# A change to a kernel

A Trainium2 kernel in raw Bass. Each change is traced through the code before it is run; then its result is given, and at the end why.

## The inputs

From the reference program:

~~~python
kernel_name = 'mk_rec_standalone_d1_rec_r8_469b24'
~~~

The reference program's inputs, by name, type and shape:

~~~text
r_dense: float32 [2048, 13]
r_sparse: int32 [2048, 26]
L0_rec_embed_tables: float32 [26, 12500, 32]
L0_rec_att_w_w: float32 [32, 8]
L0_rec_att_w_b: float32 [8]
L0_rec_att_d_w: float32 [8, 1]
L0_rec_att_d_b: float32 [1]
L0_rec_fin_w: float32 [45, 1]
L0_rec_fin_b: float32 [1]
~~~

## The kernel

This version passes the check below.

~~~python
from contextlib import ExitStack
import concourse.bass as bass
from concourse import mybir
P = 128
G = 4
COL_TILES = 4
PAIRS_C = 4
PAIRS_G = COL_TILES * PAIRS_C
TILE = P // COL_TILES
GROUPS_B = 8
ROWS_G = P // GROUPS_B
PAIRS_B = GROUPS_B * PAIRS_G
RING = 8
HIDDEN = 6
BATCH = 4
ROWS_SP = 16
SP_FIELD = 21
TILES_SP = (1, 1, 2, 2)
PLACED = 2
SP_PLACE = 20
SP_FIRST = 13
LOOK = (11, 18)
LOOK_TILES = (4, 4)
CHUNKS = 7
CHUNK_ROWS = 14
PART_ROWS = CHUNKS * CHUNK_ROWS
STEPS = (slice(0, 4), slice(4, 7))
STEP_FIRST = 1
SPREAD = (1, 5)
FIRST_FIELDS = 13
def layout(n_fields, n_dense):
    at, cols = 0, {}
    for name, width in (("offset", n_fields), ("w", TILE), ("fin", GROUPS_B * TILE), ("d", 2 * TILE), ("bias_a", 1),
                        ("bias_s", 1), ("dense_w", n_dense), ("fin_b", 1), ("ident", P),
                        ("look_base", 1), ("look_row", CHUNK_ROWS)):
        cols[name] = slice(at, at + width)
        at += width
    return cols, at
def attention_fm(nc, dense, sparse, tables, params, sp_index, out):
    f32, i32 = mybir.dt.float32, mybir.dt.int32
    ALU, ACT, AX = mybir.AluOpType, mybir.ActivationFunctionType, mybir.AxisListType
    B, F = sparse.shape
    V, D = tables.shape[1:]
    N_DENSE = dense.shape[1]
    T = B // P
    QUADS = T // G
    PAIRS = F * (F - 1) // 2
    GROUPS = -(-PAIRS // PAIRS_G)
    BANKS = -(-GROUPS // GROUPS_B)
    FULL = BANKS - 1
    LAST = PAIRS - (GROUPS - 1) * PAIRS_G
    LAST_C = -(-LAST // COL_TILES)
    EARLY_PAIRS = FULL * PAIRS_B
    END_GROUPS = GROUPS - FULL * GROUPS_B
    WIDTH = (GROUPS - 1) * PAIRS_G + LAST_C * COL_TILES
    COPIES = F - 1
    LOOKS = len(LOOK)
    WHOLE = V // PART_ROWS
    REST = V - WHOLE * PART_ROWS
    assert WHOLE == P - 1 and 0 < REST and CHUNK_ROWS * D <= PAIRS_C * P
    LOOKED = [(n, g) for n in range(LOOKS) for g in range(G - LOOK_TILES[n], G)]
    LOOK_STEPS = len(LOOKED) * len(STEPS)
    def tiles_through_look(n):
        return sum(LOOK_TILES[:n + 1])
    def look_step(f):
        step = f - STEP_FIRST
        if 0 <= step < LOOK_STEPS:
            return *LOOKED[step // len(STEPS)], step % len(STEPS)
    def looked_tile(f):
        step = look_step(f - 1)
        if step and step[2] == len(STEPS) - 1:
            return step[:2]
    for n in range(LOOKS):
        assert STEP_FIRST + tiles_through_look(n) * len(STEPS) < LOOK[n]
    assert (LOOK[-1] - 1) * LOOK[-1] // 2 < (GROUPS_B + 2) * PAIRS_G
    def gathers_of(f):
        if f in LOOK:
            return G - LOOK_TILES[LOOK.index(f)]
        return G - PLACED if f == SP_FIELD else G
    PLACED_COLS = slice((G - PLACED) * D, G * D)
    assert FIRST_FIELDS <= SP_FIRST < SP_PLACE < SP_FIELD and len(TILES_SP) == QUADS and max(TILES_SP) <= PLACED
    assert G * D == P and B % (P * G) == 0 and RING < GROUPS and 1 < END_GROUPS
    pieces = []
    for f in range(F):
        a, end = f * (f - 1) // 2, f * (f + 1) // 2
        while a < end:
            b = min(end, (a // PAIRS_G + 1) * PAIRS_G)
            pieces.append((f, a, b))
            a = b
    PIECES = len(pieces)
    def pieces_before_field(f):
        return sum(1 for piece in pieces if piece[0] < f)
    def pieces_through_group(g):
        return sum(1 for piece in pieces if piece[1] < (g + 1) * PAIRS_G)
    def groups_of(f):
        first, end = f * (f - 1) // 2 // PAIRS_G, f * (f + 1) // 2 // PAIRS_G
        return list(range(first, GROUPS if f == F - 1 else end)) if f else []
    batch_ends = [gr for gr in range(GROUPS) if gr == GROUPS - 1 or
                  gr % BATCH == BATCH - 1 and gr < FULL * GROUPS_B or
                  gr == GROUPS - 4]
    assert groups_of(F - 1) == [GROUPS - 3, GROUPS - 2, GROUPS - 1] and groups_of(F - 2) == [GROUPS - 4]
    BATCHES = len(batch_ends)
    def batches_through_group(gr):
        return 1 + sum(1 for end in batch_ends if end < gr)
    def place(gr):
        return gr % BATCH * 2 + gr % GROUPS_B // BATCH
    EARLY_FIELD = 1 + next(f for f in range(F) if FULL * GROUPS_B in groups_of(f))
    assert EARLY_FIELD < F - 1
    def pairs_c(gr):
        return PAIRS_C if gr < GROUPS - 1 else LAST_C
    cols, _ = layout(F, N_DENSE)
    ctx = ExitStack()
    with ctx:
        def sb(name, shape, dt=f32):
            return ctx.enter_context(nc.sbuf_tensor(name, shape, dt))
        def psum(name, shape):
            return ctx.enter_context(nc.psum_tensor(name, shape, f32))
        def sem(name):
            return ctx.enter_context(nc.semaphore(name))
        par = sb("par", [P, params.shape[1]])
        ids = sb("ids", [P, T, F], i32)
        clamped = sb("clamped", [P, T, F])
        wrap = sb("wrap", [P, T, F])
        moved = sb("moved", [P, T, F])
        rows_first = sb("rows_first", [P, G, FIRST_FIELDS], i32)
        rows = sb("rows", [P, T, F], i32)
        emb = sb("emb", [P, F, G * D])
        emb_placed = sb("emb_placed", [P, QUADS, PLACED * D])
        sp_ids = sb("sp_ids", [T, P], i32)
        sp_clamped = sb("sp_clamped", [T, P])
        sp_wrap = sb("sp_wrap", [T, P])
        sp_rows = sb("sp_rows", [T, P], i32)
        look_table = sb("look_table", [P, LOOKS, CHUNKS, CHUNK_ROWS * D])
        look_id = sb("look_id", [P, LOOKS, T])
        look_part = sb("look_part", [P, LOOKS, T])
        look_chunk = sb("look_chunk", [P, LOOKS, T])
        look_i = sb("look_i", [P, LOOKS, T])
        look_now = sb("look_now", [P, LOOKS, G])
        look_mask = sb("look_mask", [P, LOOKS, T, CHUNK_ROWS])
        onehot = sb("onehot", [P, CHUNKS, G * P])
        look_masked = sb("look_masked", [P, D, CHUNK_ROWS])
        emb_t = sb("emb_t", [P, COPIES, P])
        ring = sb("ring", [P, RING, PAIRS_C, COL_TILES, P])
        hidden = sb("hidden", [P, HIDDEN, PAIRS_C * P])
        second_s = sb("second_s", [P, PAIRS_C * P])
        second_f = sb("second_f", [P, PAIRS_C * P])
        score = sb("score", [P, G, WIDTH])
        final = sb("final", [P, G, WIDTH])
        expd = sb("expd", [P, G, PAIRS])
        weighed = sb("weighed", [P, G, PAIRS])
        neg_max = sb("neg_max", [P, G])
        neg_max_early = sb("neg_max_early", [P, G])
        neg_max_late = sb("neg_max_late", [P, G])
        rise = sb("rise", [P, G])
        fade = sb("fade", [P, G])
        early = sb("early", [P, 2, G])
        late = sb("late", [P, 2, G])
        faded = sb("faded", [P, 2, G])
        total = sb("total", [P, 2, G])
        inv = sb("inv", [P, G])
        pooled = sb("pooled", [P, T])
        feats = sb("feats", [P, T, N_DENSE])
        feats_w = sb("feats_w", [P, T, N_DENSE])
        linear = sb("linear", [P, T])
        linear_b = sb("linear_b", [P, T])
        logit = sb("logit", [P, T])
        decay = sb("decay", [P, T])
        decay1 = sb("decay1", [P, T])
        prob = sb("prob", [P, T])
        turned = [psum(f"turned{i}", [P, PAIRS_C * P]) for i in range(2)]
        first = [psum(f"first{i}", [P, PAIRS_C * P]) for i in range(2)]
        sums_s = psum("sums_s", [P, PAIRS_C * P])
        sums_f = psum("sums_f", [P, PAIRS_C * P])
        back_s = psum("back_s", [P, PAIRS_C, P])
        back_f = psum("back_f", [P, PAIRS_C, P])
        looked_rows = back_s[:].rearrange("p c b -> p (c b)")[:, 0:CHUNK_ROWS * D]
        chunk_of = back_f[:].rearrange("p c b -> p (c b)")
        ids_in = sem("ids_in")
        offsets_in = sem("offsets_in")
        par_in = sem("par_in")
        feats_in = sem("feats_in")
        rows_steps = sem("rows_steps")
        rows_first_ready = sem("rows_first_ready")
        rows_ready = sem("rows_ready")
        sp_ids_in = sem("sp_ids_in")
        sp_steps = sem("sp_steps")
        sp_rows_ready = sem("sp_rows_ready")
        sp_gathered = sem("sp_gathered")
        sp_quads_ready = sem("sp_quads_ready")
        placed_gathered = sem("placed_gathered")
        placed = sem("placed")
        gathered = [sem(f"gathered{f}") for f in range(F)]
        transposed = sem("transposed")
        look_table_in = [sem(f"look_table_in{n}") for n in range(len(LOOK))]
        look_table_zero = sem("look_table_zero")
        look_id_steps = sem("look_id_steps")
        look_mask_made = sem("look_mask_made")
        look_now_made = sem("look_now_made")
        chunks_spread = sem("chunks_spread")
        onehot_made = sem("onehot_made")
        looked = sem("looked")
        look_masked_done = sem("look_masked_done")
        look_summed = sem("look_summed")
        emb_copied = sem("emb_copied")
        pieces_done = sem("pieces_done")
        first_done = sem("first_done")
        relu_done = sem("relu_done")
        scores_done = sem("scores_done")
        finals_done = sem("finals_done")
        second_s_done = sem("second_s_done")
        second_f_done = sem("second_f_done")
        second_f_end_done = sem("second_f_end_done")
        back_s_done = sem("back_s_done")
        back_f_done = sem("back_f_done")
        score_done = sem("score_done")
        score_end_done = sem("score_end_done")
        final_done = sem("final_done")
        early_max_done = sem("early_max_done")
        early_exp_done = sem("early_exp_done")
        early_num_done = sem("early_num_done")
        late_max_done = sem("late_max_done")
        max_done = sem("max_done")
        rise_done = sem("rise_done")
        fade_done = sem("fade_done")
        late_exp_done = sem("late_exp_done")
        late_num_done = sem("late_num_done")
        faded_done = sem("faded_done")
        total_done = sem("total_done")
        inv_done = sem("inv_done")
        pooled_done = sem("pooled_done")
        linear_steps = sem("linear_steps")
        logit_done = sem("logit_done")
        decay_done = sem("decay_done")
        decay1_done = sem("decay1_done")
        prob_done = sem("prob_done")
        stored = sem("stored")
        def scores_in_bank(places):
            return back_s[:].rearrange("p c (e g j) -> p e g c j", g=G, j=COL_TILES)[:, places]
        def finals_in_bank(places):
            return back_f[:].rearrange("p c (j e g) -> p e g c j", e=GROUPS_B, g=G)[:, places]
        every = slice(0, GROUPS_B)
        end_whole = slice(0, GROUPS_B, 2)
        end_last = slice(place(GROUPS - 1), place(GROUPS - 1) + 1)
        assert END_GROUPS == BATCH + 1
        def pairs_of(tile, gr, n):
            cut = tile[:, :, gr * PAIRS_G:(gr + n) * PAIRS_G]
            return cut.rearrange("p g (e c j) -> p e g c j", c=PAIRS_C, j=COL_TILES)
        block = ctx.enter_context(nc.Block())
        @block.sync
        def _(sp):
            sp.dma_start(ids[:], sparse.rearrange("(p t) f -> p t f", t=T)).then_inc(ids_in, 16)
            sp.dma_start(feats[:], dense.rearrange("(p t) n -> p t n", t=T)).then_inc(feats_in, 16)
            sp.dma_start(sp_ids[:], sp_index).then_inc(sp_ids_in, 16)
            sp.wait_ge(look_table_zero, 1)
            for n, f in enumerate(LOOK):
                if n:
                    sp.wait_ge(look_table_in[n - 1], 48)
                whole = tables[f, 0:WHOLE * PART_ROWS].rearrange("(p c i) d -> p c (i d)", p=WHOLE, c=CHUNKS)
                most = WHOLE // 16 * 16
                sp.dma_start(look_table[0:most, n], whole[0:most]).then_inc(look_table_in[n], 16)
                sp.dma_start(look_table[most:WHOLE, n], whole[most:]).then_inc(look_table_in[n], 16)
                rest = tables[f:f + 1, WHOLE * PART_ROWS:].rearrange("f i d -> f (i d)")
                sp.dma_start(look_table[WHOLE:, n].rearrange("p c e -> p (c e)")[:, 0:REST * D], rest
                             ).then_inc(look_table_in[n], 16)
            stacked = tables.rearrange("f v d -> (f v) d")
            sp.wait_ge(sp_rows_ready, 1)
            tiles = 0
            for q in range(QUADS):
                for i in range(PLACED - TILES_SP[q], PLACED):
                    t = q * G + G - PLACED + i
                    for p in range(0, P, ROWS_SP):
                        _, at = nc.values_load_multi_w_load_instructions(
                            sp_rows[t:t + 1, p:p + ROWS_SP], engines=(mybir.EngineType.SP,), min_val=0,
                            max_val=F * V - 1, skip_runtime_bounds_check_because="rows are clamped to their table")
                        for k in range(ROWS_SP):
                            sp.dma_start(emb_placed[p + k:p + k + 1, q, i * D:(i + 1) * D],
                                         stacked[bass.ds(at[k], 1), :]).then_inc(sp_gathered, 16)
                    tiles += 1
                    sp.wait_ge(sp_gathered, tiles * P * 16)
                sp.sem_inc(sp_quads_ready, 1)
            sp.wait_ge(prob_done, 1)
            sp.dma_start(out.rearrange("(p t) -> p t", t=T), prob[:]).then_inc(stored, 16)
            sp.wait_ge(stored, 16)
        @block.gpsimd
        def _(pool):
            stacked = tables.rearrange("f v d -> (f v) d")
            pool.wait_ge(rows_first_ready, 1)
            for q in range(QUADS):
                for f in range(F):
                    if q == 0 and f == FIRST_FIELDS:
                        pool.wait_ge(rows_ready, 1)
                    if q == 0 and f == SP_FIRST:
                        for n in range(QUADS):
                            for i in range(PLACED - TILES_SP[n]):
                                t = n * G + G - PLACED + i
                                pool.indirect_dma_start(
                                    emb_placed[:, n, i * D:(i + 1) * D], None, stacked,
                                    bass.IndirectOffsetOnAxis(ap=rows[:, t, SP_FIELD:SP_FIELD + 1], axis=0),
                                ).then_inc(placed_gathered, 16)
                    if q and gathers_of(f):
                        pool.wait_ge(transposed, (q - 1) * F + f + 1)
                    for g in range(gathers_of(f)):
                        if q == 0 and f < FIRST_FIELDS:
                            row = rows_first[:, g, f:f + 1]
                        else:
                            row = rows[:, q * G + g, f:f + 1]
                        pool.indirect_dma_start(
                            emb[:, f, g * D:(g + 1) * D], None, stacked, bass.IndirectOffsetOnAxis(ap=row, axis=0),
                        ).then_inc(gathered[f], 16)
        @block.tensor
        def _(pe):
            ident = par[:, cols["ident"]]
            w = par[:, cols["w"]]
            fin = par[:, cols["fin"]].rearrange("p (e r) -> p e r", e=GROUPS_B)
            d_sel = par[:, cols["d"]].rearrange("p (e r) -> p e r", e=2)
            pe.wait_ge(par_in, 16)
            with pe.Fori(0, QUADS) as q:
                def spread_chunks(n):
                    if n:
                        pe.wait_ge(onehot_made, q * (LOOKS * CHUNKS) + n * CHUNKS)
                    else:
                        pe.wait_ge(look_now_made, q + 1)
                    for g in range(G - LOOK_TILES[n], G):
                        number = look_now[:, n, g:g + 1].broadcast_to((P, P))
                        mm = nc.tensor.matmul(chunk_of[:, g * P:(g + 1) * P], number, ident, start=True, stop=True)
                    mm.then_inc(chunks_spread, 1)
                def look_up(n, g, part):
                    pe.wait_ge(look_table_in[n], 48)
                    pe.wait_ge(onehot_made, q * (LOOKS * CHUNKS) + n * CHUNKS + STEPS[part].stop)
                    if part == 0 and LOOKED.index((n, g)):
                        pe.wait_ge(look_masked_done, q * len(LOOKED) + LOOKED.index((n, g)))
                    for c in range(STEPS[part].start, STEPS[part].stop):
                        mm = nc.tensor.matmul(looked_rows, onehot[:, c, g * P:(g + 1) * P], look_table[:, n, c, :],
                                              start=c == 0, stop=c == CHUNKS - 1)
                    mm.then_inc(looked, 1)
                def beside(f):
                    if f in SPREAD:
                        spread_chunks(SPREAD.index(f))
                    if look_step(f):
                        look_up(*look_step(f))
                def transpose_step(f):
                    if f in LOOK:
                        pe.wait_ge(look_summed, q * len(LOOKED) + tiles_through_look(LOOK.index(f)))
                    if gathers_of(f):
                        pe.wait_ge(gathered[f], (q + 1) * (16 * gathers_of(f)))
                    if f == SP_FIELD:
                        pe.wait_ge(placed, q + 1)
                    if f >= 2:
                        pe.wait_ge(emb_copied, q * COPIES + (f - 1))
                    nc.tensor.transpose(turned[f % 2][:, 0:P], emb[:, f, :], ident).then_inc(transposed, 1)
                def first_products(gr):
                    pe.wait_ge(pieces_done, q * PIECES + pieces_through_group(gr))
                    if gr >= 2:
                        pe.wait_ge(relu_done, q * GROUPS + (gr - 1))
                    n = pairs_c(gr)
                    for j in range(COL_TILES):
                        mm = nc.tensor.matmul(first[gr % 2][j * TILE:(j + 1) * TILE, 0:n * P], w,
                                              ring[:, gr % RING, 0:n, j, :], start=True, stop=True)
                    mm.then_inc(first_done, 1)
                def final_products(gr):
                    n, e = gr // GROUPS_B, gr % GROUPS_B
                    if e == 0 and n:
                        pe.wait_ge(second_f_done, q * FULL + n)
                    row = fin[:, place(gr), :]
                    for j in range(COL_TILES):
                        mm = nc.tensor.matmul(sums_f[j * TILE:(j + 1) * TILE, 0:pairs_c(gr) * P], row,
                                              ring[:, gr % RING, 0:pairs_c(gr), j, :], start=e == 0,
                                              stop=e == GROUPS_B - 1 or gr >= GROUPS - 2, skip_group_check=True)
                    mm.then_inc(finals_done, 1)
                def score_products(batch):
                    first_gr, end = batch_ends[batch - 1] + 1 if batch else 0, batch_ends[batch]
                    n = first_gr // GROUPS_B
                    pe.wait_ge(relu_done, q * GROUPS + (end + 1))
                    if first_gr % GROUPS_B == 0 and n:
                        pe.wait_ge(second_s_done, q * BANKS + n)
                    for gr in range(first_gr, end + 1):
                        tile, half = place(gr) // 2, place(gr) % 2
                        cut = slice(0, pairs_c(gr) * P)
                        mm = nc.tensor.matmul(sums_s[tile * TILE:(tile + 1) * TILE, cut], d_sel[:, half, :],
                                              hidden[:, gr % HIDDEN, cut], start=half == 0,
                                              stop=half == 1 or gr >= FULL * GROUPS_B, skip_group_check=True)
                    mm.then_inc(scores_done, 1)
                def finals_back(n):
                    if n < FULL:
                        pe.wait_ge(second_f_done, q * FULL + (n + 1))
                    else:
                        pe.wait_ge(second_f_end_done, q + 1)
                    if n:
                        pe.wait_ge(final_done, q * BANKS + n)
                    for c in range(PAIRS_C):
                        mm = nc.tensor.transpose(back_f[:, c, :], second_f[:, c * P:(c + 1) * P], ident)
                    mm.then_inc(back_f_done, 1)
                def scores_back(n):
                    pe.wait_ge(second_s_done, q * BANKS + (n + 1))
                    if n:
                        pe.wait_ge(score_done, q * FULL + n)
                    for c in range(PAIRS_C):
                        mm = nc.tensor.transpose(back_s[:, c, :], second_s[:, c * P:(c + 1) * P], ident)
                    mm.then_inc(back_s_done, 1)
                transpose_step(0)
                transpose_step(1)
                for f in range(1, F - 1):
                    done = groups_of(f)
                    for gr in done:
                        if gr == done[-1] and f + 1 < F - 1:
                            transpose_step(f + 1)
                            beside(f)
                        first_products(gr)
                        if gr - 1 in batch_ends:
                            score_products(batch_ends.index(gr - 1))
                        final_products(gr)
                        if gr and gr % GROUPS_B == 0:
                            finals_back(gr // GROUPS_B - 1)
                            scores_back(gr // GROUPS_B - 1)
                    if not done:
                        transpose_step(f + 1)
                        beside(f)
                transpose_step(F - 1)
                score_products(BATCHES - 2)
                first_products(GROUPS - 3)
                final_products(GROUPS - 3)
                first_products(GROUPS - 2)
                first_products(GROUPS - 1)
                final_products(GROUPS - 2)
                score_products(BATCHES - 1)
                final_products(GROUPS - 1)
                scores_back(FULL)
                finals_back(FULL)
        @block.scalar
        def _(act):
            act.dma_start(par[:, cols["offset"]], params[:, cols["offset"]]).then_inc(offsets_in, 16)
            rest = slice(cols["offset"].stop, params.shape[1])
            act.dma_start(par[:, rest], params[:, rest]).then_inc(par_in, 16)
            act.wait_ge(par_in, 16)
            act.wait_ge(look_mask_made, 1)
            with act.Fori(0, QUADS) as q:
                def copy_step(f):
                    if f:
                        act.wait_ge(pieces_done, q * PIECES + pieces_before_field(f + 1))
                    else:
                        act.wait_ge(transposed, q * F + 1)
                    nc.scalar.activation(emb_t[:, f, :], turned[f % 2][:, 0:P], ACT.Copy).then_inc(emb_copied, 1)
                def relu_group(gr):
                    act.wait_ge(first_done, q * GROUPS + (gr + 1))
                    if gr >= HIDDEN:
                        act.wait_ge(scores_done, q * BATCHES + batches_through_group(gr - HIDDEN))
                    cut = slice(0, pairs_c(gr) * P)
                    nc.scalar.activation(hidden[:, gr % HIDDEN, cut], first[gr % 2][:, cut], ACT.Relu,
                                         bias=par[:, cols["bias_a"]]).then_inc(relu_done, 1)
                def copy_finals(n):
                    act.wait_ge(finals_done, q * GROUPS + (n + 1) * GROUPS_B)
                    if n:
                        act.wait_ge(back_f_done, q * BANKS + n)
                    nc.scalar.activation(second_f[:], sums_f[:], ACT.Copy).then_inc(second_f_done, 1)
                def copy_scores(n):
                    act.wait_ge(scores_done, q * BATCHES + batches_through_group(min((n + 1) * GROUPS_B, GROUPS) - 1))
                    if n:
                        act.wait_ge(back_s_done, q * BANKS + n)
                    nc.scalar.activation(second_s[:], sums_s[:], ACT.Identity,
                                         bias=par[:, cols["bias_s"]]).then_inc(second_s_done, 1)
                def finals_home(n):
                    act.wait_ge(back_f_done, q * BANKS + (n + 1))
                    whole = GROUPS_B if n < FULL else END_GROUPS - 1
                    mv = nc.scalar.activation(pairs_of(final, n * GROUPS_B, whole),
                                              finals_in_bank(every if n < FULL else end_whole), ACT.Copy)
                    if n == FULL:
                        end = final[:, :, (GROUPS - 1) * PAIRS_G:].rearrange("p g (c j) -> p g c j", j=COL_TILES)
                        mv = nc.scalar.activation(end, finals_in_bank(end_last)[:, 0, :, 0:LAST_C, :], ACT.Copy)
                    mv.then_inc(final_done, 1)
                def scores_home(n):
                    act.wait_ge(back_s_done, q * BANKS + (n + 1))
                    nc.scalar.activation(pairs_of(score, n * GROUPS_B, GROUPS_B), scores_in_bank(every),
                                         ACT.Copy).then_inc(score_done, 1)
                def exponentiate_early():
                    act.wait_ge(early_max_done, q + 1)
                    for g in range(G):
                        nc.scalar.activation(expd[:, g, 0:EARLY_PAIRS], score[:, g, 0:EARLY_PAIRS], ACT.Exp,
                                             bias=neg_max_early[:, g:g + 1],
                                             accum_out=early[:, 0, g:g + 1]).then_inc(early_exp_done, 1)
                def place_rows():
                    act.wait_ge(placed_gathered, (QUADS * PLACED - sum(TILES_SP)) * 16)
                    act.wait_ge(sp_quads_ready, q + 1)
                    of_quad = emb_placed[:].rearrange("p q d -> p (q d)")[:, bass.ds(q * (PLACED * D), PLACED * D)]
                    nc.scalar.activation(emb[:, SP_FIELD, PLACED_COLS], of_quad, ACT.Copy).then_inc(placed, 1)
                copy_step(0)
                nc.scalar.activation(look_now[:], look_chunk[:, :, bass.ds(q * G, G)], ACT.Copy
                                     ).then_inc(look_now_made, 1)
                for f in range(1, F):
                    if f == SP_PLACE:
                        place_rows()
                    done = groups_of(f)
                    for gr in done:
                        if gr == done[-1] and f < COPIES:
                            copy_step(f)
                        relu_group(gr)
                        if gr == done[-1] and f == EARLY_FIELD:
                            exponentiate_early()
                        if gr % GROUPS_B == GROUPS_B - 1:
                            copy_finals(gr // GROUPS_B)
                        if gr and gr % GROUPS_B == 0:
                            copy_scores(gr // GROUPS_B - 1)
                            finals_home(gr // GROUPS_B - 1)
                            scores_home(gr // GROUPS_B - 1)
                    if not done:
                        copy_step(f)
                copy_scores(FULL)
                finals_home(FULL)
                act.wait_ge(max_done, q + 1)
                for g in range(G):
                    nc.scalar.activation(expd[:, g, EARLY_PAIRS:], score[:, g, EARLY_PAIRS:PAIRS], ACT.Exp,
                                         bias=neg_max[:, g:g + 1],
                                         accum_out=late[:, 0, g:g + 1]).then_inc(late_exp_done, 1)
                    if g == 1:
                        act.wait_ge(rise_done, q + 1)
                        nc.scalar.activation(fade[:], rise[:], ACT.Exp).then_inc(fade_done, 1)
            act.wait_ge(logit_done, 1)
            nc.scalar.activation(decay[:], logit[:], ACT.Exp, scale=-1.0).then_inc(decay_done, 1)
        @block.vector
        def _(dve):
            nc.vector.memset(look_table[P - TILE:].rearrange("p n c e -> p n (c e)")[:, :, REST * D:], 0.0
                             ).then_inc(look_table_zero, 1)
            dve.wait_ge(ids_in, 16)
            dve.wait_ge(offsets_in, 16)
            made = 0
            for t, f, to, ready in ((G, FIRST_FIELDS, rows_first, rows_first_ready), (T, F, rows, rows_ready)):
                nc.vector.tensor_scalar(clamped[:, 0:t, 0:f], ids[:, 0:t, 0:f], float(-V), float(V - 1),
                                        ALU.max, ALU.min).then_inc(rows_steps, 1)
                dve.wait_ge(rows_steps, made + 1)
                nc.vector.tensor_scalar(wrap[:, 0:t, 0:f], clamped[:, 0:t, 0:f], 0.0, float(V),
                                        ALU.is_lt, ALU.mult).then_inc(rows_steps, 1)
                offset = par[:, cols["offset"]][:, 0:f].unsqueeze(1).broadcast_to((P, t, f))
                nc.vector.tensor_tensor(moved[:, 0:t, 0:f], clamped[:, 0:t, 0:f], offset, ALU.add).then_inc(rows_steps, 1)
                dve.wait_ge(rows_steps, made + 3)
                made += 3
                nc.vector.tensor_tensor(to[:], moved[:, 0:t, 0:f], wrap[:, 0:t, 0:f], ALU.add).then_inc(ready, 1)
                dve.wait_ge(ready, 1)
            for n, f in enumerate(LOOK):
                made = n * 4
                nc.vector.tensor_tensor(look_id[:, n, :], clamped[:, :, f], wrap[:, :, f], ALU.add
                                        ).then_inc(look_id_steps, 1)
                dve.wait_ge(look_id_steps, made + 1)
                nc.vector.tensor_scalar(look_part[:, n, :], look_id[:, n, :], 1.0 / CHUNK_ROWS,
                                        -0.5 * (CHUNK_ROWS - 1) / CHUNK_ROWS, ALU.mult, ALU.add
                                        ).then_inc(look_id_steps, 1)
                dve.wait_ge(look_id_steps, made + 2)
                nc.vector.tensor_scalar(look_chunk[:, n, :], look_part[:, n, :], 2.0 ** 23, -2.0 ** 23,
                                        ALU.add, ALU.add).then_inc(look_id_steps, 1)
                dve.wait_ge(look_id_steps, made + 3)
                nc.vector.scalar_tensor_tensor(look_i[:, n, :], look_chunk[:, n, :], float(-CHUNK_ROWS),
                                               look_id[:, n, :], ALU.mult, ALU.add).then_inc(look_id_steps, 1)
            dve.wait_ge(par_in, 16)
            dve.wait_ge(look_id_steps, 4 * LOOKS)
            rows_of = par[:, cols["look_row"]].unsqueeze(1).broadcast_to((P, LOOKS * T, CHUNK_ROWS))
            i_of = look_i[:].rearrange("p n t -> p (n t)").unsqueeze(2).broadcast_to((P, LOOKS * T, CHUNK_ROWS))
            nc.vector.tensor_tensor(look_mask[:].rearrange("p n t i -> p (n t) i"), rows_of, i_of, ALU.is_equal
                                    ).then_inc(look_mask_made, 1)
            dve.wait_ge(sp_ids_in, 16)
            nc.vector.tensor_scalar(sp_clamped[:], sp_ids[:], float(-V), float(V - 1), ALU.max, ALU.min
                                    ).then_inc(sp_steps, 1)
            dve.wait_ge(sp_steps, 1)
            nc.vector.tensor_scalar(sp_wrap[:], sp_clamped[:], 0.0, float(V), ALU.is_lt, ALU.mult).then_inc(sp_steps, 1)
            dve.wait_ge(sp_steps, 2)
            nc.vector.scalar_tensor_tensor(sp_rows[:], sp_clamped[:], float(SP_FIELD * V), sp_wrap[:], ALU.add, ALU.add
                                           ).then_inc(sp_rows_ready, 1)
            dve.wait_ge(feats_in, 16)
            dense_w = par[:, cols["dense_w"]].unsqueeze(1).broadcast_to((P, T, N_DENSE))
            nc.vector.tensor_tensor(feats_w[:], feats[:], dense_w, ALU.mult).then_inc(linear_steps, 1)
            dve.wait_ge(linear_steps, 1)
            nc.vector.tensor_reduce(linear[:], feats_w[:], AX.X, ALU.add).then_inc(linear_steps, 1)
            dve.wait_ge(linear_steps, 2)
            nc.vector.tensor_scalar(linear_b[:], linear[:], par[:, cols["fin_b"]], None, ALU.add).then_inc(linear_steps, 1)
            with dve.Fori(0, QUADS) as q:
                def make_onehots(n, part):
                    if part == 0:
                        dve.wait_ge(chunks_spread, q * LOOKS + (n + 1))
                    if n:
                        dve.wait_ge(looked, q * LOOK_STEPS + (tiles_through_look(n - 1) - 1) * len(STEPS) + (part + 1))
                    tiles = slice((G - LOOK_TILES[n]) * P, G * P)
                    for c in range(STEPS[part].start, STEPS[part].stop):
                        nc.vector.tensor_scalar(onehot[:, c, tiles], chunk_of[:, tiles], float(-c), par[:, cols["look_base"]],
                                                ALU.add, ALU.is_equal).then_inc(onehot_made, 1)
                def take_looked(n, g):
                    tile = LOOKED.index((n, g))
                    dve.wait_ge(looked, q * LOOK_STEPS + (tile + 1) * len(STEPS))
                    mask = look_mask[:, n, bass.ds(q * G + g, 1), :].broadcast_to((P, D, CHUNK_ROWS))
                    nc.vector.tensor_tensor(look_masked[:], looked_rows.rearrange("p (i d) -> p d i", d=D), mask,
                                            ALU.mult).then_inc(look_masked_done, 1)
                    dve.wait_ge(look_masked_done, q * len(LOOKED) + (tile + 1))
                    nc.vector.tensor_reduce(emb[:, LOOK[n], g * D:(g + 1) * D], look_masked[:], AX.X, ALU.add
                                            ).then_inc(look_summed, 1)
                def pair_products(f, a, b):
                    gr, at = a // PAIRS_G, a % PAIRS_G
                    i = a - f * (f - 1) // 2
                    n = b - a
                    if at == 0 and gr >= RING:
                        dve.wait_ge(finals_done, q * GROUPS + (gr - RING + 1))
                    slot = ring[:, gr % RING].rearrange("p c j b -> p (c j) b")
                    nc.vector.tensor_tensor(slot[:, at:at + n, :], emb_t[:, i:i + n, :],
                                            turned[f % 2][:, 0:P].unsqueeze(1).broadcast_to((P, n, P)),
                                            ALU.mult).then_inc(pieces_done, 1)
                for f in range(1, F):
                    dve.wait_ge(transposed, q * F + (f + 1))
                    dve.wait_ge(emb_copied, q * COPIES + f)
                    for field, a, b in pieces:
                        if field == f:
                            pair_products(f, a, b)
                    if looked_tile(f):
                        take_looked(*looked_tile(f))
                    for n in range(LOOKS):
                        for part in range(len(STEPS)):
                            if f == STEP_FIRST + sum(LOOK_TILES[:n]) * len(STEPS) + part - (1 if n else 0):
                                make_onehots(n, part)
                    if f == EARLY_FIELD:
                        dve.wait_ge(score_done, (q + 1) * FULL)
                        nc.vector.tensor_reduce(neg_max_early[:], score[:, :, 0:EARLY_PAIRS], AX.X, ALU.max,
                                                negate=True).then_inc(early_max_done, 1)
                dve.wait_ge(final_done, q * BANKS + FULL)
                for g in range(G):
                    dve.wait_ge(early_exp_done, q * G + (g + 1))
                    nc.vector.tensor_tensor_reduce(
                        out=weighed[:, g, 0:EARLY_PAIRS], in0=expd[:, g, 0:EARLY_PAIRS],
                        in1=final[:, g, 0:EARLY_PAIRS], scale=1.0, scalar=0.0, op0=ALU.mult, op1=ALU.add,
                        accum_out=early[:, 1, g:g + 1]).then_inc(early_num_done, 1)
                dve.wait_ge(finals_done, (q + 1) * GROUPS)
                dve.wait_ge(back_f_done, q * BANKS + FULL)
                nc.vector.tensor_copy(second_f[:], sums_f[:]).then_inc(second_f_end_done, 1)
                dve.wait_ge(back_s_done, (q + 1) * BANKS)
                nc.vector.tensor_copy(pairs_of(score, FULL * GROUPS_B, END_GROUPS - 1),
                                      scores_in_bank(end_whole))
                end = score[:, :, (GROUPS - 1) * PAIRS_G:].rearrange("p g (c j) -> p g c j", j=COL_TILES)
                nc.vector.tensor_copy(end, scores_in_bank(end_last)[:, 0, :, 0:LAST_C, :]
                                      ).then_inc(score_end_done, 1)
                dve.wait_ge(score_end_done, q + 1)
                nc.vector.tensor_reduce(neg_max_late[:], score[:, :, EARLY_PAIRS:PAIRS], AX.X, ALU.max,
                                        negate=True).then_inc(late_max_done, 1)
                dve.wait_ge(late_max_done, q + 1)
                nc.vector.tensor_tensor(neg_max[:], neg_max_early[:], neg_max_late[:], ALU.min).then_inc(max_done, 1)
                dve.wait_ge(max_done, q + 1)
                nc.vector.tensor_tensor(rise[:], neg_max[:], neg_max_early[:], ALU.subtract).then_inc(rise_done, 1)
                dve.wait_ge(final_done, (q + 1) * BANKS)
                for g in range(G):
                    dve.wait_ge(late_exp_done, q * G + (g + 1))
                    if g == G - 1:
                        dve.wait_ge(faded_done, q + 1)
                        nc.vector.tensor_tensor(total[:, 0], faded[:, 0], late[:, 0], ALU.add).then_inc(total_done, 1)
                    nc.vector.tensor_tensor_reduce(
                        out=weighed[:, g, EARLY_PAIRS:], in0=expd[:, g, EARLY_PAIRS:],
                        in1=final[:, g, EARLY_PAIRS:PAIRS], scale=1.0, scalar=0.0, op0=ALU.mult, op1=ALU.add,
                        accum_out=late[:, 1, g:g + 1]).then_inc(late_num_done, 1)
                    if g == 1:
                        dve.wait_ge(fade_done, q + 1)
                        dve.wait_ge(early_num_done, (q + 1) * G)
                        nc.vector.tensor_tensor(faded[:], early[:], fade[:].unsqueeze(1).broadcast_to((P, 2, G)),
                                                ALU.mult).then_inc(faded_done, 1)
                dve.wait_ge(total_done, q * 2 + 1)
                nc.vector.reciprocal(inv[:], total[:, 0]).then_inc(inv_done, 1)
                dve.wait_ge(late_num_done, (q + 1) * G)
                nc.vector.tensor_tensor(total[:, 1], faded[:, 1], late[:, 1], ALU.add).then_inc(total_done, 1)
                dve.wait_ge(total_done, (q + 1) * 2)
                dve.wait_ge(inv_done, q + 1)
                nc.vector.tensor_tensor(pooled[:, bass.ds(q * G, G)], total[:, 1], inv[:], ALU.mult).then_inc(pooled_done, 1)
            dve.wait_ge(pooled_done, QUADS)
            dve.wait_ge(linear_steps, 3)
            nc.vector.tensor_tensor(logit[:], pooled[:], linear_b[:], ALU.add).then_inc(logit_done, 1)
            dve.wait_ge(decay_done, 1)
            nc.vector.tensor_scalar(decay1[:], decay[:], 1.0, None, ALU.add).then_inc(decay1_done, 1)
            dve.wait_ge(decay1_done, 1)
            nc.vector.reciprocal(prob[:], decay1[:]).then_inc(prob_done, 1)
def lay_out_params(att_w, att_b, att_d, att_d_b, fin_w, fin_b, n_fields, vocab):
    import numpy as np
    D, H = att_w.shape
    n_dense = fin_w.shape[0] - D
    cols, width = layout(n_fields, n_dense)
    par = np.zeros((P, width), np.float32)
    par[:, cols["offset"]] = np.arange(n_fields) * vocab
    w = par[:, cols["w"]]
    fin = np.zeros((P, GROUPS_B, TILE), np.float32)
    d = np.zeros((P, 2, TILE), np.float32)
    bias_a = par[:, cols["bias_a"]]
    for g in range(G):
        w[g * D:(g + 1) * D, g * H:(g + 1) * H] = att_w
        for e in range(GROUPS_B):
            fin[g * D:(g + 1) * D, e, e * G + g] = fin_w[:D, 0]
        for j in range(COL_TILES):
            r = j * TILE + g * H
            bias_a[r:r + H, 0] = att_b
            for e in range(2):
                d[r:r + H, e, e * ROWS_G + g * COL_TILES + j] = att_d[:, 0]
    par[:, cols["fin"]] = fin.reshape(P, -1)
    par[:, cols["d"]] = d.reshape(P, -1)
    par[:, cols["bias_s"]] = att_d_b
    par[:, cols["dense_w"]] = fin_w[D:, 0]
    par[:, cols["fin_b"]] = fin_b
    par[:, cols["ident"]] = np.eye(P)
    par[:, cols["look_base"]] = (np.arange(P) * CHUNKS)[:, None]
    par[:, cols["look_row"]] = np.arange(CHUNK_ROWS)
    return par
def kernel(r_dense, r_sparse, L0_rec_embed_tables, L0_rec_att_w_w, L0_rec_att_w_b, L0_rec_att_d_w,
           L0_rec_att_d_b, L0_rec_fin_w, L0_rec_fin_b):
    import numpy as np
    import concourse.bacc as bacc
    from concourse.bass_utils import run_bass_kernel_spmd
    tables = np.ascontiguousarray(L0_rec_embed_tables)
    arrays = {
        "dense": np.ascontiguousarray(r_dense),
        "sparse": np.ascontiguousarray(r_sparse),
        "tables": tables,
        "params": lay_out_params(np.asarray(L0_rec_att_w_w), np.asarray(L0_rec_att_w_b), np.asarray(L0_rec_att_d_w),
                                 np.asarray(L0_rec_att_d_b), np.asarray(L0_rec_fin_w), np.asarray(L0_rec_fin_b),
                                 tables.shape[0], tables.shape[1]),
        "sp_index": np.ascontiguousarray(np.asarray(r_sparse)[:, SP_FIELD].reshape(P, -1).T),
    }
    nc = bacc.Bacc("TRN2", target_bir_lowering=False, num_devices=1)
    args = [nc.dram_tensor(name, a.shape, mybir.dt.from_np(a.dtype), kind="ExternalInput").ap()
            for name, a in arrays.items()]
    out = nc.dram_tensor("out", (arrays["dense"].shape[0],), mybir.dt.float32, kind="ExternalOutput").ap()
    attention_fm(nc, *args, out)
    return run_bass_kernel_spmd(nc, [arrays], core_ids=[0]).results[0]["out"]
~~~

## The check

Each version is built for the chip and then run in the instruction-level simulator with its race detector on. The run must end, and the outputs must be finite and agree with the reference within bounds. A version can fail by a data race, a semaphore race, a deadlock, NaN or inf, wrong values, a read of memory that it has not written, or a refusal by the build. The simulator fills memory that was never written with NaN and refuses most reads of bytes that still belong to an earlier tile.

## Change 1, to the kernel above

~~~diff
--- before.py
+++ after.py
@@ -6,6 +6,7 @@
 COL_TILES = 4
 PAIRS_C = 4
 PAIRS_G = COL_TILES * PAIRS_C
+HALF = G // 2
 TILE = P // COL_TILES
 GROUPS_B = 8
 ROWS_G = P // GROUPS_B
@@ -27,7 +28,12 @@
 STEPS = (slice(0, 4), slice(4, 7))
 STEP_FIRST = 1
 SPREAD = (1, 5)
+WARM_COLS = 512
+WARM_HEAD = 7
+WARM_QUAD = 5
 FIRST_FIELDS = 13
+def warm_cols(f):
+    return 256 if f <= 10 or f >= 24 else 512 if f >= 17 else 0
 def layout(n_fields, n_dense):
     at, cols = 0, {}
     for name, width in (("offset", n_fields), ("w", TILE), ("fin", GROUPS_B * TILE), ("d", 2 * TILE), ("bias_a", 1),
@@ -189,7 +195,7 @@
         sp_quads_ready = sem("sp_quads_ready")
         placed_gathered = sem("placed_gathered")
         placed = sem("placed")
-        gathered = [sem(f"gathered{f}") for f in range(F)]
+        gathered = [[sem(f"gathered{f}_{i}") for i in range(2)] for f in range(F)]
         transposed = sem("transposed")
         look_table_in = [sem(f"look_table_in{n}") for n in range(len(LOOK))]
         look_table_zero = sem("look_table_zero")
@@ -306,7 +312,7 @@
                             row = rows[:, q * G + g, f:f + 1]
                         pool.indirect_dma_start(
                             emb[:, f, g * D:(g + 1) * D], None, stacked, bass.IndirectOffsetOnAxis(ap=row, axis=0),
-                        ).then_inc(gathered[f], 16)
+                        ).then_inc(gathered[f][g // HALF], 16)
         @block.tensor
         def _(pe):
             ident = par[:, cols["ident"]]
@@ -314,6 +320,10 @@
             fin = par[:, cols["fin"]].rearrange("p (e r) -> p e r", e=GROUPS_B)
             d_sel = par[:, cols["d"]].rearrange("p (e r) -> p e r", e=2)
             pe.wait_ge(par_in, 16)
+            def keep_warm(bank, cols_of):
+                nc.tensor.matmul(bank[:, 0:cols_of], ident, par[:, 0:cols_of], start=True, stop=True)
+            for _ in range(WARM_HEAD):
+                keep_warm(first[0], WARM_COLS)
             with pe.Fori(0, QUADS) as q:
                 def spread_chunks(n):
                     if n:
@@ -339,14 +349,19 @@
                     if look_step(f):
                         look_up(*look_step(f))
                 def transpose_step(f):
+                    if f >= 2:
+                        pe.wait_ge(emb_copied, q * COPIES + (f - 1))
                     if f in LOOK:
                         pe.wait_ge(look_summed, q * len(LOOKED) + tiles_through_look(LOOK.index(f)))
-                    if gathers_of(f):
-                        pe.wait_ge(gathered[f], (q + 1) * (16 * gathers_of(f)))
+                    if gathers_of(f) > HALF:
+                        pe.wait_ge(gathered[f][0], (q + 1) * (16 * HALF))
+                        if warm_cols(f):
+                            keep_warm(turned[f % 2], warm_cols(f))
+                        pe.wait_ge(gathered[f][1], (q + 1) * (16 * (gathers_of(f) - HALF)))
+                    elif gathers_of(f):
+                        pe.wait_ge(gathered[f][0], (q + 1) * (16 * gathers_of(f)))
                     if f == SP_FIELD:
                         pe.wait_ge(placed, q + 1)
-                    if f >= 2:
-                        pe.wait_ge(emb_copied, q * COPIES + (f - 1))
                     nc.tensor.transpose(turned[f % 2][:, 0:P], emb[:, f, :], ident).then_inc(transposed, 1)
                 def first_products(gr):
                     pe.wait_ge(pieces_done, q * PIECES + pieces_through_group(gr))
@@ -399,6 +414,8 @@
                     mm.then_inc(back_s_done, 1)
                 transpose_step(0)
                 transpose_step(1)
+                for _ in range(WARM_QUAD):
+                    keep_warm(first[0], WARM_COLS)
                 for f in range(1, F - 1):
                     done = groups_of(f)
                     for gr in done:
~~~

### Trace

1. The hunks in order.
- `HALF = G // 2`: a new constant, 2.
- `WARM_COLS = 512`, `WARM_HEAD = 7`, `WARM_QUAD = 5`, and `warm_cols(f)`: 256 for f ≤ 10 or f ≥ 24, 512 for 17..23, 0 for 11..16.
- `gathered` becomes two semaphores per field.
- The Pool gathers increment `gathered[f][g // HALF]`.
- `keep_warm` writes `bank[:, 0:cols_of]` from `ident` and `par[:, 0:cols_of]`; seven of them go into `first[0]` before the loop.
- `transpose_step`: the `emb_copied` wait moves to the top, the gather wait is split in two, and a warm matmul into `turned[f % 2]` sits between the halves.
- Five warm matmuls into `first[0]` follow `transpose_step(1)` in every quad.

2. Sizes. `len(TILES_SP) == QUADS` gives QUADS = 4, and D = 32. The assert on `groups_of(F - 1)` fits F = 26: PAIRS = 325, GROUPS = 21, `groups_of(25)` = range(18, 21), `groups_of(24)` = range(17, 18). So COPIES = 25, BANKS = 3, FULL = 2, BATCHES = 6 (ends 3, 7, 11, 15, 17, 20).

3. Semaphore count. The old kernel has about 52 named semaphores plus 26. The new one has about 52 plus 52, near 104. The Trainium skill, page "Trainium Architecture — The Big Picture", gives 256 per NeuronCore. How many the builder reserves is not printed.

4. Gather counts. With four gathers, g = 0, 1 add 32 to half 0 and g = 2, 3 add 32 to half 1 per quad. The waits are (q+1)·32 and (q+1)·16·(4−2): 32 at q = 0, 64 at q = 1, 128 at q = 3. Field 21 has two gathers, both on half 0, and the `elif` waits (q+1)·32. Fields 11 and 18 have none. Can quad q+1 gathers fill quad q's count? `pool.wait_ge(transposed, (q - 1) * F + f + 1)` holds them until that field's transpose is complete. Each wait equals the full total issued so far.

5. Operands of `keep_warm`. The width of `par` is 26 + 32 + 256 + 64 + 2 + N_DENSE + 1 + 128 + 1 + 14 = 524 + N_DENSE, so 512 columns lie inside it. The output `[128, 512]` fp32 fills one bank exactly. Both operands are fp32 in SBUF and start at partition 0, like the matmuls in `spread_chunks`. The operands are legal.

6. Who writes `par[:, 0:cols_of]` before TensorE reads it? Two DMAs on the ScalarE queue write `par`:
`act.dma_start(par[:, cols["offset"]], ...).then_inc(offsets_in, 16)` covers columns 0..25, and
`act.dma_start(par[:, rest], ...).then_inc(par_in, 16)` covers columns 26 onward.
Before the head matmuls TensorE runs only `pe.wait_ge(par_in, 16)`. The old TensorE code read `ident`, `w`, `fin`, `d`, all in `rest`. The new read starts at column 0, inside `offset`.

7. Does `par_in` reaching 16 imply the offsets DMA has landed? ScalarE issues the second DMA with no wait on `offsets_in`. The Trainium skill, page "DMA: Bandwidth & Descriptors", states that completion is not first-in-first-out per issuing engine and that the ordering an author has is a DMA's own completion semaphore. The same page says a semaphore write lands after earlier writes of the same SDMA engine, and both DMAs span 128 partitions, so the chip may happen to order them; the page still warns that sharing a queue is no substitute for the wait. The only wait on `offsets_in` is `dve.wait_ge(offsets_in, 16)`. TensorE joins that chain first at `gathered[0][0]` in `transpose_step(0)`, through `rows_first_ready`, which comes after the seven head matmuls. So the first head matmul reads `par[:, 0:26]` with no wait on `offsets_in` between it and the DMA that writes those bytes. If the DMA has landed in simulated time, this is likely an unordered read against a write; if not, it is a read of unwritten bytes. The offsets DMA is issued first and is the smaller, so the former is the likelier.

8. Later reads of `par`. From `transpose_step(0)` of q = 0 on, `gathered[0][0] >= 32` follows `rows_first_ready`, which follows `offsets_in`. The warm matmuls inside the loop are covered for `par`.

9. Warm matmul into `turned[f % 2]`, f ≥ 2. Earlier readers are `copy_step(f - 2)` and the `pair_products` of field f−2. The wait `emb_copied >= q*25 + (f - 1)` now stands above the warm matmul. It means `copy_step(f - 2)` is complete, and that step waited `pieces_done >= q*PIECES + pieces_before_field(f - 1)`, which includes field f−2. For f = 2 this is count 1, and field 0 has no pieces. For f = 25 it is count 24, `copy_step(23)`. The moved wait closes this one.

10. Warm matmul then transpose in the same bank. The Trainium skill, page "PSUM — Partial Sum Buffer", states that matmuls start and complete in program order, so the transpose overwrites columns 0..127 last. Readers wait on `transposed`, which the transpose itself increments, and read only `0:P`. Values are unchanged.

11. Fields 0 and 1 at q > 0, which have no `emb_copied` wait. `turned[0]` was last read for field 24 and `turned[1]` for field 25 of the previous quad. `first_products(20)` waited `pieces_done >= q*PIECES + pieces_through_group(20)`, which is every piece. `copy_step(24)` precedes `relu_group(17)` on ScalarE, and `first_products(19)` waits `relu_done >= q*21 + 18`. Both readers are done before the next quad begins. In `transpose_step(1)` the warm matmul writes `turned[1]` while `copy_step(0)` reads `turned[0]`, a different bank.

12. `WARM_QUAD` matmuls into `first[0]`. The last reader is `relu_group(20)` of quad q−1. `score_products(BATCHES - 1)` has end = 20 and waits `relu_done >= q*21 + 21`, which covers it. The next reader, `relu_group(0)`, waits on `first_done` from `first_products(0)`, whose four `start=True` matmuls overwrite all 128 partitions and 512 columns. No accumulation group is open in `first` or `turned` at these points.

13. Deadlock from the moved wait. It changes place only among other waits inside one step, and the warm matmul increments nothing. No new cycle arises.

14. Weighing. Steps 4 and 8 to 13 close. Step 7 does not: the head matmuls read `par[:, 0:26]` ordered only by `par_in`, while those columns are signalled by `offsets_in`. The missing order holds on every schedule and is met at TensorE's first instruction. A refusal over the semaphore count is possible but unlikely. The forecast is a data race between the offsets DMA and the first `keep_warm(first[0], WARM_COLS)`, with an unwritten read as the lesser alternative.

Verdict before the run: it fails with a data race (chance of passing: 14 in 100).

### Result

The version passed the check.

## Why change 1 passed

A near version failed with a semaphore race:

~~~text
SemaphoreRace: PE (I-6731) waits for semaphore $114 gathered0 >= 16, which can be met by Pool (I-5506) (incremented it to 16) and also by Pool (I-5515) (incremented it to 64): on hardware the wait may pass after either.
~~~

From that version to this one:

~~~diff
--- before.py
+++ after.py
@@ -7,4 +7,5 @@
 PAIRS_C = 4
 PAIRS_G = COL_TILES * PAIRS_C
+HALF = G // 2
 TILE = P // COL_TILES
 GROUPS_B = 8
@@ -33,5 +34,5 @@
 FIRST_FIELDS = 13
 def warm_cols(f):
-    return 128 if f <= 10 or f >= 24 else 256 if f >= 17 else 0
+    return 256 if f <= 10 or f >= 24 else 512 if f >= 17 else 0
 def layout(n_fields, n_dense):
     at, cols = 0, {}
@@ -195,5 +196,5 @@
         placed_gathered = sem("placed_gathered")
         placed = sem("placed")
-        gathered = [sem(f"gathered{f}") for f in range(F)]
+        gathered = [[sem(f"gathered{f}_{i}") for i in range(2)] for f in range(F)]
         transposed = sem("transposed")
         look_table_in = [sem(f"look_table_in{n}") for n in range(len(LOOK))]
@@ -312,5 +313,5 @@
                         pool.indirect_dma_start(
                             emb[:, f, g * D:(g + 1) * D], None, stacked, bass.IndirectOffsetOnAxis(ap=row, axis=0),
-                        ).then_inc(gathered[f], 16)
+                        ).then_inc(gathered[f][g // HALF], 16)
         @block.tensor
         def _(pe):
@@ -353,9 +354,11 @@
                     if f in LOOK:
                         pe.wait_ge(look_summed, q * len(LOOKED) + tiles_through_look(LOOK.index(f)))
-                    for g in range(gathers_of(f)):
-                        if warm_cols(f) or g == gathers_of(f) - 1:
-                            pe.wait_ge(gathered[f], q * (16 * gathers_of(f)) + 16 * (g + 1))
-                        if warm_cols(f) and g < gathers_of(f) - 1:
+                    if gathers_of(f) > HALF:
+                        pe.wait_ge(gathered[f][0], (q + 1) * (16 * HALF))
+                        if warm_cols(f):
                             keep_warm(turned[f % 2], warm_cols(f))
+                        pe.wait_ge(gathered[f][1], (q + 1) * (16 * (gathers_of(f) - HALF)))
+                    elif gathers_of(f):
+                        pe.wait_ge(gathered[f][0], (q + 1) * (16 * gathers_of(f)))
                     if f == SP_FIELD:
                         pe.wait_ge(placed, q + 1)
~~~

The tightest place is the split gather wait. Each half has its own semaphore (`then_inc(gathered[f][g // HALF], 16)`), and `pe.wait_ge(gathered[f][0], (q + 1) * (16 * HALF))` asks for all that was issued on it: 32 at q = 0, 128 at q = 3. `pool.wait_ge(transposed, (q - 1) * F + f + 1)` holds back the next quad's gathers.

The message supports a rule for several DMAs in flight on one semaphore: an increment that the wait does not count must be ordered after the wait or after the increments that it counts. In-order increments from one compute engine, such as those behind `early_exp_done`, pass the check with partial waits. The near version put four gathers on `gathered[f]` and waited `16 * (g + 1)`; its `gathered0 >= 16` could be met by I-5506 or I-5515. The original kernel waited for the full `(q + 1) * (16 * gathers_of(f))`. The message counts whole steps of 16; the Trainium skill, page "DMA: Bandwidth & Descriptors", has each engine add 1, so gathers in flight mix. Those partial waits guarded only warm matmuls, which do not read `emb`.

The head matmuls read `par[:, 0:26]` after `par_in` alone. The offsets DMA precedes the `rest` DMA on one queue, both span 128 partitions and so use 16 engines, and that page says a semaphore write lands after its engine's earlier writes. Within one ring a later packet's write is not ordered after an earlier packet's write, but the semaphore write is, so the full count of `par_in` shows that the offsets DMA has landed too. On the chip: not run.

The trace in hindsight. Step 7's forecast did not come true. It quoted the rule on semaphore writes, then set it aside: "the page still warns that sharing a queue is no substitute for the wait". That warning concerns a DMA that reads what an earlier DMA wrote, issued with no wait; here the reader is TensorE, after the later DMA's full count. The page's counterexample is a later DMA on one engine. The printed `act.dma_start` lines show the offsets DMA first and both over all 128 partitions, so both use the same 16 engines. Step 14's "The missing order holds on every schedule" assumed that only a DMA's own semaphore orders its bytes. The passing version has this read, and the check raised nothing.

Step 3 miscounted: 59 semaphores besides `gathered`, so 59 + 52 = 111, not about 104. Step 4 closed the real semaphore risk correctly.

To carry over. When a new read covers bytes of an earlier DMA but waits only on a later DMA of the same queue, take the order only from the later DMA's full count, and only if the later DMA uses every engine of the earlier one: in a ring a later packet's write is not ordered after an earlier packet's write, but each engine's semaphore write lands after its earlier writes. A pass of the check does not prove that order. When a gather wait is split, check that each wait value equals the total issued on its own semaphore, or that every increment it does not count is ordered after the wait or after the increments it counts.
